# A change to a kernel

A Trainium2 kernel in raw Bass. Each change is traced through the code before it is run; then its result is given, and at the end why.

## The inputs

From the reference program:

~~~python
kernel_name = 'mk_conv_attn_hybrid_d2_conv_nhwc512_r4_12e8d4'
~~~

The reference program's inputs, by name, type and shape:

~~~text
x: float32 [8, 16, 16, 128]
L0_conv_Wf: float32 [128, 16]
L0_conv_bf: float32 [16]
L0_conv_Wg: float32 [128, 16]
L0_conv_bg: float32 [16]
L0_conv_Wh: float32 [128, 16]
L0_conv_bh: float32 [16]
L0_conv_Wv: float32 [16, 128]
L0_conv_bv: float32 [128]
L0_conv_gamma: float32 []
L1_attn_v: float32 [128, 1]
L1_attn_W1: float32 [128, 128]
L1_attn_W2: float32 [128, 128]
L1_attn_W3: float32 [128, 128]
L1_ffn_Wr: float32 [8, 128]
L1_ffn_br: float32 [8]
L1_ffn_W1: float32 [8, 128, 256]
L1_ffn_b1: float32 [8, 256]
L1_ffn_W2: float32 [8, 256, 128]
L1_ffn_b2: float32 [8, 128]
~~~

## The kernel

This version passes the check below. Parts that the changes do not touch are left out, as marked.

~~~python
from contextlib import ExitStack
import numpy as np
import concourse.bass as bass
from concourse import mybir
F32 = mybir.dt.float32
BF16 = mybir.dt.bfloat16
F16 = mybir.dt.float16
I32 = mybir.dt.int32
U32 = mybir.dt.uint32
ALU = mybir.AluOpType
ACT = mybir.ActivationFunctionType
AX_X = mybir.AxisListType.X
P = 128
B = 8
S = 256
D = 128
DH = 16
WIN = 5
OLD = WIN - 1
HALF = S // P
TS = 16
TILES = S // TS
E = 8
HID = 256
HH = HID // P
UNITS = E * HH
LEAD = 7
ACC_LAG = 11
W5 = WIN * B
W4 = OLD * B
HCOLS = (S + WIN) * B
STG = (TS + WIN) * B
B2_STEP = 14
EPS = 1e-5
WS = 64.0
NODES = 64
NODE_H = (np.log(22.0) - np.log(1e-8)) / (NODES - 1)
def node_constants():
    a = np.exp(np.log(1e-8) + NODE_H * np.arange(NODES)).astype(np.float32)
    h = np.float32(NODE_H)
    return a, h, float(np.sum(float(h) * np.tanh(a.astype(np.float64))))
def shape_constants():
    a, h, _ = node_constants()
    c = np.zeros((P, 2 * P + 1 + E + W4), np.float32)
    c[:, 0:P] = np.eye(P)
    c[0:NODES, P:2 * P] = h * np.float32(WS)
    c[NODES, P:2 * P] = 1.0
    c[0:NODES, 2 * P] = a / 2
    c[:, 2 * P + 1:2 * P + 1 + E] = np.arange(E)
    for j in range(OLD):
        c[:, 2 * P + 1 + E + j * B:2 * P + 1 + E + (j + 1) * B] = -np.log(OLD - j) * WS
    return c
def build(nc, x, Wf, bf, Wg, bg, Wh, bh, Wv, bv, gamma, v, W1, W2, W3, Wr, br, F1, b1, F2, b2, consts, out):
# ... lines 54 to 56 left out
    with ExitStack() as ctx:
        def sb(name, shape, dt=F32):
            return ctx.enter_context(nc.sbuf_tensor(name, shape, dt))
        def pair(name, shape, dt=F32):
            return [sb(f"{name}{i}", shape, dt) for i in range(2)]
        def sem(name):
            return ctx.enter_context(nc.semaphore(name))
        bank = [ctx.enter_context(nc.psum_tensor(f"bank{i}", [P, 512], F32)) for i in range(8)]
# ... lines 65 to 76 left out
        def parts(name, n):
            return [sb(f"{name}_{i}", [P, n], F16) for i in range(2)]
# ... lines 79 to 87 left out
        bvc = sb("bvc", [P, 1])
        wr_rows = sb("wr_rows", [E, D])
        wrT = sb("wrT", [P, E])
        brb = sb("brb", [P, E])
        f1 = sb("f1", [P, E, HID])
        f2 = sb("f2", [P, UNITS, D])
        b1_rows = sb("b1_rows", [UNITS, P])
        b1T = sb("b1T", [P, UNITS])
        b2s = sb("b2s", [E, D])
        neghalf = sb("neghalf", [P, HALF])
        x_tok = sb("x_tok", [P, B * HALF, D])
# ... lines 99 to 103 left out
        esum = pair("esum", [P, HALF])
        rsum = pair("rsum", [P, HALF])
        prob = pair("prob", [P, HALF, S])
        probT = pair("probT", [P, HALF, S])
        ctxT = pair("ctxT", [DH, S])
# ... lines 109 to 114 left out
        hn = pair("hn", [P, HALF, D])
        hT = sb("hT", [P, S + WIN, B])
        hp = [sb(f"hp{i}", [P, S + WIN, B], F16) for i in range(2)]
        hst = pair("hst", [P, STG])
        hpst = [pair(f"hpst{i}_", [P, STG], F16) for i in range(2)]
# ... lines 120 to 122 left out
        GF = pair("GF", [P, W4])
        Z = pair("Z", [NODES, W4])
        DE = pair("DE", [P, W5, 2])
        CC = pair("CC", [P, W5 + B, 2])
# ... lines 127 to 144 left out
        ul = sb("ul", [P, E])
        rl = sb("rl", [P, E])
        el = sb("el", [P, E])
        es = sb("es", [P, 1])
        ers = sb("ers", [P, 1])
        rprob = sb("rprob", [P, E])
        r2 = sb("r2", [P, E])
        comb = pair("comb", [P, E])
        combT = sb("combT", [E, P])
        hid = pair("hid", [P, P])
        psA = bank[0:2]
        psS = bank[2:4]
        psH = bank[4]
        psO = bank[5:7]
        psT = bank[7]
        def hidden(k, u):
            return (psA if k >= TILES and u % 2 else [psH] * 2)[0][:, 0:P]
        ld_cst, ld_w, ld_attn, ld_bias, ld_ffn = (sem(n) for n in ("ld_cst", "ld_w", "ld_attn", "ld_bias", "ld_ffn"))
        ld_x = [sem(f"ld_x{g}") for g in range(4)]
        prep = sem("prep")
        pads, init = sem("pads"), sem("init")
        xt_ps, xt_sb, xt_sb_act, fg_ps, f_sb, g_sb, hh_ps, hh_sb = (
            sem(n) for n in ("xt_ps", "xt_sb", "xt_sb_act", "fg_ps", "f_sb", "g_sb", "hh_ps", "hh_sb"))
        wt_ps, wt_sb = sem("wt_ps"), sem("wt_sb")
        sc_ps, mx_done, exp_done, rs_done, pn_done = (sem(n) for n in ("sc_ps", "mx_done", "exp_done", "rs_done", "pn_done"))
        pt_ps, pt_sb, cx_ps, cx_sb, o_ps, t1_done = (sem(n) for n in ("pt_ps", "pt_sb", "cx_ps", "cx_sb", "o_ps", "t1_done"))
        tk_ps, bst_done, bmv_done, bve_done, brs_done, bnm_done = (
            sem(n) for n in ("tk_ps", "bst_done", "bmv_done", "bve_done", "brs_done", "bnm_done"))
        pn_act_done = sem("pn_act_done")
        hn_done, ht_ps, ht_done = sem("hn_done"), sem("ht_ps"), sem("ht_done")
        hst_loaded = sem("hst_loaded")
        hpst_loaded = [sem(f"hpst_loaded{i}") for i in range(2)]
        h1_done, h2_done = sem("h1_done"), sem("h2_done")
        split, fsplit = sem("split"), sem("fsplit")
        projected = sem("projected")
        t1_ready = sem("t1_ready")
        tf_ready = sem("tf_ready")
        t2_ready = sem("t2_ready")
        score_ready = sem("score_ready")
        th_ready = sem("th_ready")
        crit_ready = sem("crit_ready")
        z_ready = sem("z_ready")
        r1_ready = sem("r1_ready")
        r2_ready = sem("r2_ready")
        g_ready = sem("g_ready")
        f_ready = sem("f_ready")
# ... lines 191 to 207 left out
        SPLITS = 4 * 2 + 2 + 2
        block = ctx.enter_context(nc.Block())
        def bc(ap, n=WIN):
            return ap.unsqueeze(1).to_broadcast([P, n, B])
        def in5(ap):
            return ap.rearrange("p (w b) -> p w b", b=B)
        def over_tiles(eng, tile):
            for k in range(2):
                tile(k, TS * k, TS, True)
            with eng.Fori(0, (TILES - 2) // 2) as p:
                base = p * (2 * TS)
                tile(2, base + 2 * TS, TS, True)
                tile(3, base + 3 * TS, TS, True)
            tile(TILES, TS * TILES, TS, False)
            tile(TILES + 1, TS * (TILES + 1), ACC_LAG, False)
        def experts_step(k, base, i, last):
            j, jb = k - 1, base - TS
            j2, jb2 = k - 2, base - 2 * TS
            has, has2 = j >= 0 and not last, j2 >= 0
            unit = expert = None
            if i >= LEAD and has:
                unit = (j % 2, jb, i - LEAD)
            if i < LEAD and has2:
                unit = (j2 % 2, jb2, i - LEAD + UNITS)
            if i >= ACC_LAG and (i - ACC_LAG) % 2 == 0 and has:
                expert = (j % 2, jb, (i - ACC_LAG) // 2)
            if i < ACC_LAG and (i - ACC_LAG) % 2 == 0 and has2 and (i + TS - ACC_LAG) // 2 < E:
                expert = (j2 % 2, jb2, (i + TS - ACC_LAG) // 2)
            return ((j % 2, jb) if has else None), unit, expert
        @block.sync
        def _(sp):
            sp.dma_start(cst[:, :], consts).then_inc(ld_cst, 16)
            for g in range(4):
                sp.dma_start(x_tok[:, 4 * g:4 * g + 4, :], x_tok_dram[:, 4 * g:4 * g + 4, :]).then_inc(ld_x[g], 16)
            for dst, src in ((w1[:, :], W1), (w2[:, :], W2), (w3[:, :], W3), (vcol[:, :], v)):
                sp.dma_start(dst, src).then_inc(ld_w, 16)
            sp.dma_start(brb[:, :], br.partition_broadcast(P)).then_inc(ld_ffn, 16)
            sp.dma_start(wr_rows[:, :], Wr).then_inc(ld_ffn, 16)
            sp.dma_start(b1_rows[:, :], b1.rearrange("e (u p) -> (e u) p", p=P)).then_inc(ld_ffn, 16)
            sp.dma_start(b2s[:, :], b2).then_inc(ld_ffn, 16)
            sp.dma_start(f1[:, :, :], F1.rearrange("e d h -> d e h")).then_inc(ld_ffn, 16)
            sp.dma_start(f2[:, :, :], F2.rearrange("e (u p) d -> p (e u) d", p=P)).then_inc(ld_ffn, 16)
            staged = [(hT, hst, hst_loaded)] + [(hp[i], hpst[i], hpst_loaded[i]) for i in range(2)]
            def load(m, base):
                for src, dst, done in staged:
                    flat = src[:, :, :].rearrange("p t b -> p (t b)")
                    sp.dma_start(dst[m % 2][:, :], flat[:, bass.ds(base * B, STG)]).then_inc(done, 16)
            def reload(m, base):
                sp.wait_ge(th_ready, base - TS + 1)
                load(m, base)
            def store(j, base):
                end = base + TS
                sp.wait_ge(acc_done, end)
                sp.wait_ge(b2_done, end)
                sp.dma_start(out_dram[:, bass.ds(base, TS), :], acc[j % 2][:, :]).then_inc(stored, 16)
            sp.wait_ge(ht_done, B)
            sp.wait_ge(pads, 3)
            sp.wait_ge(h2_done, B)
            load(2, 2 * TS)
            for _, _, done in staged:
                sp.wait_ge(done, 16)
            load(3, 3 * TS)
            with sp.Fori(0, (TILES - 4) // 2) as p:
                base = p * (2 * TS)
                for j in range(2):
                    store(j, base + j * TS)
                    reload(j, base + (j + 4) * TS)
            for j in range(TILES - 4, TILES):
                store(j, j * TS)
            sp.wait_ge(stored, (TILES + 1) * TS)
        @block.gpsimd
        def _(pool):
            for t in [hT] + hp:
                pool.memset(t[:, S:S + WIN, :], 0.0).then_inc(pads, 1)
            pool.memset(neghalf[:, :], -0.5).then_inc(pads, 1)
            pool.dma_start(bhc[:, :], bh.rearrange("(p o) -> p o", o=1)).then_inc(ld_bias, 16)
            pool.dma_start(bvc[:, :], bv.rearrange("(p o) -> p o", o=1)).then_inc(ld_bias, 16)
            pool.dma_start(gam[:, :], gamma.partition_broadcast(DH)).then_inc(ld_bias, 16)
            pool.memset(acc[1][:, :], 0.0).then_inc(stored, TS)
            pool.wait_ge(pads, 4)
            def second_part_h(b):
                pool.wait_ge(h1_done, b + 1)
                pool.wait_ge(ht_done, b + 1)
                pool.tensor_tensor(hp[1][:, 0:S, b], hT[:, 0:S, b], hp[0][:, 0:S, b], ALU.subtract).then_inc(h2_done, 1)
            for b in range(B):
                pool.wait_ge(bve_done, b + 1)
                pool.tensor_tensor(brs[b % 2][:, :], bve[b % 2][:, :], neghalf[:, :], ALU.pow).then_inc(brs_done, 1)
                if b >= 1:
                    second_part_h(b - 1)
            second_part_h(B - 1)
            pool.tensor_scalar(f1s[:, :], f1[:, :, :].rearrange("p e h -> p (e h)"), WS, None, ALU.mult).then_inc(fsplit, 1)
            pool.wait_ge(fsplit, 1)
            pool.tensor_copy(f1p[0][:, :], f1s[:, :]).then_inc(fsplit, 1)
            pool.wait_ge(fsplit, 2)
            pool.tensor_tensor(f1p[1][:, :], f1s[:, :], f1p[0][:, :], ALU.subtract).then_inc(fsplit, 1)
            def tile(k, base, steps, chain):
                early, _, _ = experts_step(k, base, 0, k > TILES)
                if early:
                    par, jb = early
                    pool.wait_ge(y_ready, jb + TS)
                    t1 = t1T[:, :, :].rearrange("p t b -> p (t b)")[:, bass.ds(jb * B, TS * B)]
                    pool.tensor_tensor(t2T[:, :, :].rearrange("p b t -> p t b"), in5(t1), ybuf[par][:, :, :], ALU.add
                                       ).then_inc(t2_done, TS)
                    pool.wait_ge(ve_done, jb + TS)
                    pool.tensor_tensor(mrs[:, :], mve[:, :], neghalf[:, 0:1], ALU.pow).then_inc(rstd_done, TS)
                    pool.wait_ge(rstd_done, jb + TS)
                    pool.wait_ge(copied, jb + TS)
                    pool.tensor_scalar(xn[:, :], acc[par][:, :], mmv[:, 0:1], mrs[:, 0:1], ALU.subtract, ALU.mult
                                       ).then_inc(xn_done, TS)
                    pool.wait_ge(ers_done, jb + TS)
                    pool.tensor_scalar(rprob[:, :], el[:, :], ers[:, 0:1], None, ALU.mult).then_inc(prob_done, TS)
                    pool.wait_ge(mask_done, jb + TS)
                    pool.wait_ge(prob_done, jb + TS)
                    pool.tensor_tensor(comb[par][:, :], rprob[:, :], mask[:, :], ALU.mult).then_inc(comb_done, TS)
            over_tiles(pool, tile)
        @block.scalar
        def _(act):
            act.dma_start(wfg[:, 0:DH], Wf).then_inc(ld_attn, 16)
            act.dma_start(wfg[:, 32:32 + DH], Wg).then_inc(ld_attn, 16)
            act.dma_start(bfg[0:DH, :], bf.rearrange("(p o) -> p o", o=1)).then_inc(ld_attn, 16)
            act.dma_start(bfg[32:32 + DH, :], bg.rearrange("(p o) -> p o", o=1)).then_inc(ld_attn, 16)
            act.dma_start(wh[:, :], Wh).then_inc(ld_attn, 16)
            act.dma_start(wv[:, :], Wv).then_inc(ld_attn, 16)
            for g in (1, 3):
                act.wait_ge(xt_ps, g + 1)
                act.copy(xT[:, 2 * g:2 * g + 2, :].rearrange("p b s -> p (b s)"), bank[g][:, :]).then_inc(xt_sb_act, 1)
            def copy_g(c):
                act.wait_ge(ld_attn, 16 * 6)
                act.wait_ge(fg_ps, c + 1)
                act.activation(gT[:, 2 * c:2 * c + 2, :].rearrange("p b s -> p (b s)"), bank[6 + c % 2][32:32 + DH, :],
                               ACT.Identity, bias=bfg[32:32 + DH, 0:1]).then_inc(g_sb, 1)
            def copy_hh():
                act.wait_ge(hh_ps, 1)
                act.copy(hh[:, :, :].rearrange("p i d -> p (i d)"), bank[4][:, 0:B * HALF * DH]).then_inc(hh_sb, 1)
            def exp_rows(b):
                act.wait_ge(mx_done, b + 1)
                if b >= 2:
                    act.wait_ge(pt_ps, b - 1)
                for u in range(HALF):
                    act.activation(prob[b % 2][:, u, :], bank[b % 2][:, u * S:(u + 1) * S], ACT.Exp,
                                   bias=nmax[b % 2][:, u:u + 1], accum_out=esum[b % 2][:, u:u + 1]).then_inc(exp_done, 1)
            def normalise_prob(b):
                act.wait_ge(rs_done, b + 1)
                act.activation(prob[b % 2][:, 1, :], prob[b % 2][:, 1, :], ACT.Copy, scale=rsum[b % 2][:, 1:2]
                               ).then_inc(pn_act_done, 1)
            def copy_probT(b):
                act.wait_ge(pt_ps, b + 1)
                if b >= 2:
                    act.wait_ge(cx_ps, b - 1)
                act.copy(probT[b % 2][:, :, :].rearrange("p j n -> p (j n)"), bank[2 + b % 2][:, :]).then_inc(pt_sb, 1)
            def normalise(b):
                act.wait_ge(bnm_done, b + 1)
                act.wait_ge(brs_done, b + 1)
                if b >= 2:
                    act.wait_ge(ht_ps, b - 1)
                for u in range(HALF):
                    act.activation(hn[b % 2][:, u, :], bank[6][:, u * P:(u + 1) * P], ACT.Identity,
                                   bias=bnm[b % 2][:, u:u + 1], scale=brs[b % 2][:, u:u + 1]).then_inc(hn_done, 1)
            def copy_hT(b):
                act.wait_ge(ht_ps, b + 1)
                act.copy(hp[0][:, 0:S, b], bank[7][:, 0:S]).then_inc(h1_done, 1)
                act.copy(hT[:, 0:S, b], bank[7][:, 0:S]).then_inc(ht_done, 1)
            copy_g(0)
            for i in range(B + 4):
                if i < 3:
                    copy_g(i + 1)
                if i < B:
                    exp_rows(i)
                    normalise_prob(i)
                if i == B:
                    act.wait_ge(prep, 2)
                    act.activation(ul[:, :], vrep[:, 0:E], ACT.Gelu)
                if i == 1:
                    copy_hh()
                if 0 <= i - 1 < B:
                    copy_probT(i - 1)
                if 0 <= i - 4 < B:
                    copy_hT(i - 4)
                if 0 <= i - 3 < B:
                    normalise(i - 3)
            def tanh_of_item(p):
                act.activation(Tp[0][p][:, :], psA[p][:, 0:W5], ACT.Tanh, scale=1 / WS).then_inc(t1_ready, 1)
                act.activation(Tf[p][:, :], psA[p][:, 0:W5], ACT.Tanh, scale=1 / WS).then_inc(tf_ready, 1)
            act.wait_ge(projected, 1)
            tanh_of_item(1)
            act.wait_ge(z_ready, 1)
            act.activation(GF[1][0:NODES, :], Z[1][:, :], ACT.Tanh, bias=half_nodes, scale=half_nodes).then_inc(f_ready, 1)
            def tile(k, base, steps, chain):
                for i in range(steps):
                    first = k == 0 and i == 0
                    n = base + i
                    p = (i - 1) % 2
                    early, unit, _ = experts_step(k, base, i, k > TILES)
                    if chain and not first:
                        act.wait_ge(projected, n + 1)
                        tanh_of_item(p)
                    if early:
# ... lines 405 to 408 left out
                        if i == 8:
                            act.wait_ge(dl_done, jb + TS)
                            act.activation(ul[:, :], dl[:, :], ACT.Tanh, scale=0.5).then_inc(ul_done, TS)
                    if chain and not first:
                        act.wait_ge(score_ready, n)
                        act.activation(th[p][:, 0:W4, 1], psS[p][:, 0:W4], ACT.Tanh, bias=-K0 / 2, scale=0.5 / WS
                                       ).then_inc(th_ready, 1)
                    if early and i == 1:
# ... lines 417 to 420 left out
                    if early and i == 8:
                        act.wait_ge(ul_done, jb + TS)
                        act.activation(rl[:, :], ul[:, :], ACT.Identity, bias=1.0, scale=-1.0).then_inc(rl_done, TS)
                    if chain and not first:
                        act.wait_ge(z_ready, n + 1)
                        act.activation(GF[p][0:NODES, :], Z[p][:, :], ACT.Tanh, bias=half_nodes, scale=half_nodes).then_inc(f_ready, 1)
                    if unit:
                        jp, jb, u = unit
                        act.wait_ge(up_ps, jb + u + 1)
                        act.activation(hid[u % 2][:, :], hidden(k, u), ACT.Gelu, bias=b1T[:, u:u + 1], scale=1 / WS
                                       ).then_inc(gelu_done, 1)
            over_tiles(act, tile)
        @block.tensor
        def _(pe):
            pe.wait_ge(ld_cst, 16)
            for g in range(4):
                pe.wait_ge(ld_x[g], 16)
# ... lines 438 to 440 left out
            def project_fg(c):
                pe.wait_ge((xt_sb, xt_sb_act)[c % 2], c // 2 + 1)
                if c == 0:
                    pe.wait_ge(ld_attn, 16 * 6)
                    pe.wait_ge(prep, 1)
                if c >= 2:
                    pe.wait_ge(f_sb, c - 1)
                    pe.wait_ge(g_sb, c - 1)
                pe.matmul(bank[6 + c % 2][0:48, :], wfg[:, :], xT[:, 2 * c:2 * c + 2, :].rearrange("p b s -> p (b s)"),
                          start=True, stop=True).then_inc(fg_ps, 1)
            def project_h():
                pe.wait_ge(xt_sb, 2)
                pe.wait_ge(xt_sb_act, 2)
                for t in range(B * HALF):
                    mm = pe.matmul(bank[4][:, t * DH:(t + 1) * DH],
                                   xT[:, t // HALF, (t % HALF) * P:(t % HALF + 1) * P], wh[:, :], start=True, stop=True)
                mm.then_inc(hh_ps, 1)
                pe.wait_ge(ld_ffn, 16 * 6)
                pe.transpose(bank[5][:, 0:E], wr_rows[:, :], ident[0:E, 0:E])
                pe.transpose(bank[5][:, 64:64 + UNITS], b1_rows[:, :], ident[0:UNITS, 0:UNITS]).then_inc(wt_ps, 1)
            def scores(b):
                pe.wait_ge(f_sb, b // 2 + 1)
                pe.wait_ge(g_sb, b // 2 + 1)
                if b < 2:
                    pe.wait_ge((xt_sb, xt_sb_act)[b], 1)
                if b >= 2:
                    pe.wait_ge(exp_done, 2 * (b - 1))
                for u in range(HALF):
                    mm = pe.matmul(bank[b % 2][:, u * S:(u + 1) * S], fT[:, b, u * P:(u + 1) * P], gT[:, b, :],
                                   start=True, stop=True)
                mm.then_inc(sc_ps, 1)
            def transpose_prob(b):
                pe.wait_ge(pn_done, b + 1)
                pe.wait_ge(pn_act_done, b + 1)
                if b >= 2:
                    pe.wait_ge(pt_sb, b - 1)
                for j in range(HALF):
                    for u in range(HALF):
                        mm = pe.transpose(bank[2 + b % 2][:, j * S + u * P:j * S + (u + 1) * P],
                                          prob[b % 2][:, u, j * P:(j + 1) * P], ident)
                mm.then_inc(pt_ps, 1)
            def context(b):
                pe.wait_ge(pt_sb, b + 1)
                pe.wait_ge(hh_sb, 1)
                if b >= 1:
                    pe.wait_ge(cx_sb, b)
                for j in range(HALF):
                    mm = pe.matmul(bank[4][0:DH, 0:S], hh[:, HALF * b + j, :], probT[b % 2][:, j, :],
                                   start=(j == 0), stop=(j == HALF - 1))
                mm.then_inc(cx_ps, 1)
            def project_out(b):
                pe.wait_ge(cx_sb, b + 1)
                pe.wait_ge(wt_sb, 1)
                if b >= 1:
                    pe.wait_ge(t1_done, b)
                pe.matmul(bank[5][:, 0:S], wv[:, :], ctxT[b % 2][:, :], start=True, stop=True).then_inc(o_ps, 1)
            def transpose_t1(b):
                pe.wait_ge(t1_done, b + 1)
                if b >= 1:
                    pe.wait_ge(hn_done, 2 * b)
                    pe.wait_ge(bst_done, 2 * b)
                for u in range(HALF):
                    mm = pe.transpose(bank[6][:, u * P:(u + 1) * P], t1T[:, u * P:(u + 1) * P, b], ident)
                mm.then_inc(tk_ps, 1)
            def transpose_h(b):
                pe.wait_ge(hn_done, 2 * (b + 1))
                if b >= 1:
                    pe.wait_ge(ht_done, b)
                for u in range(HALF):
                    mm = pe.transpose(bank[7][:, u * P:(u + 1) * P], hn[b % 2][:, u, :], ident)
                mm.then_inc(ht_ps, 1)
            project_fg(0)
            for i in range(B + 4):
                if i < 3:
                    project_fg(i + 1)
                if i < B:
                    scores(i)
                if 0 <= i - 3 < B:
                    project_out(i - 3)
                if 0 <= i - 2 < B:
                    context(i - 2)
                if 0 <= i - 3 < B:
                    transpose_t1(i - 3)
                if i == 0:
                    project_h()
                if 0 <= i - 1 < B:
                    transpose_prob(i - 1)
                if 0 <= i - 4 < B:
                    transpose_h(i - 4)
            pe.wait_ge(pads, 3)
            pe.wait_ge(h1_done, B)
            pe.wait_ge(h2_done, B)
            pe.wait_ge(exp_done, 2 * B)
            pe.wait_ge(split, SPLITS)
            PRODUCTS = [(0, 0), (1, 0), (0, 1)]
            ALL_PRODUCTS = PRODUCTS + [(1, 1)]
            def product(out, weight, data, start, stop, which=PRODUCTS):
                for n, (i, j) in enumerate(which):
                    mm = pe.matmul(out, weight[i], data[j], start=(start and n == 0),
                                   stop=(stop and n == len(which) - 1))
                return mm
            w2w, w3w, w13w, vw, nvw = ([t[:, :] for t in w] for w in (w2p, w3p, w13p, vp, nvp))
            def h_parts(k, i, steps):
                if k < 2:
                    return [hp[j][:, k * TS + i:k * TS + i + steps, :].rearrange("p t b -> p (t b)") for j in range(2)]
                return [hpst[j][k % 2][:, i * B:(i + steps) * B] for j in range(2)]
            product(psA[1][:, 0:W5], w2w, h_parts(0, 0, WIN), True, True).then_inc(projected, 1)
            def early_work(i, par, jb):
# ... lines 549 to 564 left out
                if i == 13:
                    pe.wait_ge(ct_done, jb + TS)
                    pe.matmul(psT[:, 0:P], combT[:, :], b2s[:, :], start=True, stop=True).then_inc(b2_ps, TS)
            def tile(k, base, steps, chain):
                for i in range(steps):
# ... lines 570 to 628 left out
        def _(dve):
            def split2(whole, to, done):
                dve.tensor_scalar(to[0][:, :], whole, WS, None, ALU.mult).then_inc(split, 1)
                dve.wait_ge(split, done + 1)
                dve.scalar_tensor_tensor(to[1][:, :], whole, WS, to[0][:, :], ALU.mult, ALU.subtract).then_inc(split, 1)
                return done + 2
            dve.memset(wfg[:, DH:32], 0.0).then_inc(prep, 1)
            for g in (0, 2):
                dve.wait_ge(xt_ps, g + 1)
                dve.tensor_copy(xT[:, 2 * g:2 * g + 2, :].rearrange("p b s -> p (b s)"), bank[g][:, :]).then_inc(xt_sb, 1)
            dve.wait_ge(ld_w, 16 * 4)
            dve.tensor_copy(vrep[:, :], vcol[:, 0:1].to_broadcast([P, P])).then_inc(prep, 1)
            dve.tensor_tensor(w13[:, :], w1[:, :], w3[:, :], ALU.add).then_inc(prep, 1)
            def copy_f(c):
                dve.wait_ge(ld_attn, 16 * 6)
                dve.wait_ge(fg_ps, c + 1)
                dve.tensor_scalar(fT[:, 2 * c:2 * c + 2, :].rearrange("p b s -> p (b s)"), bank[6 + c % 2][0:DH, :],
                                  bfg[0:DH, 0:1], None, ALU.add).then_inc(f_sb, 1)
            copy_f(0)
            def split_weights():
                dve.wait_ge(prep, 3)
                done = 0
                for whole, to in ((w2, w2p), (w3, w3p), (w13, w13p), (vrep, vp)):
                    done = split2(whole[:, :], to, done)
                dve.wait_ge(split, done)
                for i in range(2):
                    dve.tensor_scalar(nvp[i][:, :], vp[i][:, :], -1.0, None, ALU.mult).then_inc(split, 1)
                return done + 2
            def row_max(b):
                dve.wait_ge(sc_ps, b + 1)
                if b >= 2:
                    dve.wait_ge(exp_done, 2 * (b - 1))
                dve.tensor_reduce(nmax[b % 2][:, :], bank[b % 2][:, :].rearrange("p (u m) -> p u m", u=HALF),
                                  AX_X, ALU.max, negate=True).then_inc(mx_done, 1)
            def normalise_prob(b):
                dve.wait_ge(exp_done, 2 * (b + 1))
                dve.reciprocal(rsum[b % 2][:, :], esum[b % 2][:, :]).then_inc(rs_done, 1)
                dve.wait_ge(rs_done, b + 1)
                dve.tensor_scalar(prob[b % 2][:, 0, :], prob[b % 2][:, 0, :], rsum[b % 2][:, 0:1], None, ALU.mult
                                  ).then_inc(pn_done, 1)
            def context(b):
                dve.wait_ge(ld_bias, 16 * 3)
                dve.wait_ge(cx_ps, b + 1)
                if b >= 2:
                    dve.wait_ge(o_ps, b - 1)
                dve.tensor_scalar(ctxT[b % 2][:, :], bank[4][0:DH, 0:S], bhc[:, 0:1], gam[:, 0:1], ALU.add, ALU.mult
                                  ).then_inc(cx_sb, 1)
            def residual(b):
                dve.wait_ge(o_ps, b + 1)
                dve.scalar_tensor_tensor(t1T[:, :, b], bank[5][:, 0:S], bvc[:, 0:1], xT[:, b, :], ALU.add, ALU.add
                                         ).then_inc(t1_done, 1)
            def moments(b):
                dve.wait_ge(tk_ps, b + 1)
                for u in range(HALF):
                    dve.bn_stats(bst[b % 2][:, u, :], bank[6][:, u * P:(u + 1) * P]).then_inc(bst_done, 1)
                dve.wait_ge(bst_done, 2 * (b + 1))
                if b >= 2:
                    dve.wait_ge(bnm_done, b - 1)
                for u in range(HALF):
                    ins = dve.bn_aggr(bmv[b % 2][:, u, :], bst[b % 2][:, u, :])
                ins.then_inc(bmv_done, 1)
                dve.wait_ge(bmv_done, b + 1)
                if b >= 2:
                    dve.wait_ge(brs_done, b - 1)
                dve.tensor_scalar(bve[b % 2][:, :], bmv[b % 2][:, :, 1], EPS, None, ALU.add).then_inc(bve_done, 1)
            def shift(b):
                dve.wait_ge(brs_done, b + 1)
                if b >= 2:
                    dve.wait_ge(hn_done, 2 * (b - 1))
                dve.scalar_tensor_tensor(bnm[b % 2][:, :], bmv[b % 2][:, :, 0], -1.0, brs[b % 2][:, :], ALU.mult,
                                         ALU.mult).then_inc(bnm_done, 1)
            def initial_state():
                for q in range(2):
                    dve.memset(th[q][:, :, 0], 0.0).then_inc(init, 1)
                    dve.memset(th[q][:, W4:W5, 1], 1.0).then_inc(init, 1)
                    dve.memset(CC[q][:, :, :], 0.0).then_inc(init, 1)
                    dve.memset(GF[q][NODES:P, :], 0.0).then_inc(init, 1)
                    dve.memset(Z[q][:, :], 1.0).then_inc(z_ready if q == 1 else init, 1)
                dve.memset(Rp[0][0][:, :], 0.0).then_inc(r1_ready, 1)
                dve.memset(Rp[1][0][:, :], 0.0).then_inc(r2_ready, 1)
            for i in range(B + 4):
                if i < 3:
                    copy_f(i + 1)
                if i < B:
                    row_max(i)
                if 0 <= i - 3 < B:
                    residual(i - 3)
                if 0 <= i - 2 < B:
                    context(i - 2)
                if 0 <= i - 3 < B:
                    moments(i - 3)
                if i < B:
                    normalise_prob(i)
                if 0 <= i - 3 < B:
                    shift(i - 3)
                if i == 0:
                    done = split_weights()
                if i == 1:
                    dve.wait_ge(wt_ps, 1)
                    dve.tensor_copy(wrT[:, :], bank[5][:, 0:E]).then_inc(prep, 1)
                    dve.tensor_copy(b1T[:, :], bank[5][:, 64:64 + UNITS]).then_inc(wt_sb, 1)
                    dve.wait_ge(prep, 4)
                    split2(wrT[:, :], wrp, done)
                if i == B + 1:
                    initial_state()
            dve.wait_ge(init, 9)
            dve.tensor_copy(GF[1][NODES:P, :], g_init[NODES:P, :]).then_inc(g_ready, 1)
            dve.wait_ge(tf_ready, 1)
            dve.wait_ge(t1_ready, 1)
            dve.tensor_tensor(Tp[1][1][:, :], Tf[1][:, :], Tp[0][1][:, :], ALU.subtract).then_inc(t2_ready, 1)
            dve.wait_ge(ht_done, B)
            dve.tensor_copy(ybuf[0][:, 0, :], hT[:, 0, :]).then_inc(y_ready, 1)
            for side, ready in ((0, d_ready), (1, e_ready)):
                dve.tensor_scalar(DE[0][:, :, side].rearrange("p (w b) -> p w b", b=B), bc(hT[:, 0, :]), 0.5, None,
                                  ALU.mult).then_inc(ready, 1)
            def early_work(i, par, jb, other):
                n = jb + TS
# ... lines 746 to 748 left out
                if i == 2:
                    dve.wait_ge(stats, n)
                    dve.bn_aggr(mmv[:, :], mst[:, :]).then_inc(aggr, TS)
                    dve.wait_ge(aggr, n)
                    dve.tensor_scalar(mve[:, :], mmv[:, 1:2], EPS, None, ALU.add).then_inc(ve_done, TS)
                if i == 5:
                    dve.wait_ge(xnT_done, n)
                    dve.tensor_tensor(xnT[1][par][:, :], psT[:, 0:P], xnT[0][par][:, :], ALU.subtract
                                      ).then_inc(xnT2_done, TS)
                if i == 6:
                    dve.wait_ge(lg_ps, n)
                    dve.scalar_tensor_tensor(lg[:, :], psT[:, 0:E], 1 / WS, brb[:, :], ALU.mult, ALU.add
                                             ).then_inc(lg_done, TS)
                    dve.wait_ge(lg_done, n)
                    dve.max(top[:, :], lg[:, :]).then_inc(top_done, TS)
                if i == 7:
                    dve.wait_ge(top_done, n)
                    dve.max_index(topi[:, :], top[:, :], lg[:, :]).then_inc(topi_done, TS)
                    dve.tensor_scalar(dl[:, :], lg[:, :], top[:, 0:1], None, ALU.subtract).then_inc(dl_done, TS)
                if i == 8:
                    dve.wait_ge(topi_done, n)
                    dve.tensor_copy(topf[:, :], topi[:, :]).then_inc(topf_done, TS)
                    dve.wait_ge(topf_done, n)
                    dve.tensor_scalar(mask0[:, :], iota8, topf[:, 0:1], None, ALU.is_equal).then_inc(m0_done, TS)
                if i == 9:
                    dve.wait_ge(rl_done, n)
                    dve.reciprocal(r2[:, :], rl[:, :]).then_inc(r2_done, TS)
                    other()
                    dve.wait_ge(r2_done, n)
                    dve.scalar_tensor_tensor(el[:, :], ul[:, :], 1.0, r2[:, :], ALU.add, ALU.mult).then_inc(el_done, TS)
                    dve.wait_ge(m0_done, n)
                    dve.scalar_tensor_tensor(mask[:, :], iota8, topf[:, 1:2], mask0[:, :], ALU.is_equal, ALU.add
# ... lines 781 to 793 left out
            def mix(p, a, b):
                flat = [t[p][:, a:b, :].rearrange("p c two -> p (c two)") for t in (CC, th, DE)]
                return dve.tensor_tensor_scan(flat[0], flat[1], flat[2], 0.0, ALU.mult, ALU.add)
            def halves(to, frm, side, by):
                return dve.scalar_tensor_tensor(DE[to][:, :, side].rearrange("p (w b) -> p w b", b=B),
                                                CC[frm][:, B:W5 + B, 1].rearrange("p (w b) -> p w b", b=B), by,
                                                bc(yh[:, :]), ALU.mult, ALU.add)
            def add_expert(par, jb, e):
                dve.wait_ge(down_ps, jb + 2 * (e + 1))
                if e == 0:
                    dve.wait_ge(comb_done, jb + TS)
                    dve.wait_ge(copied, jb + TS)
                else:
                    dve.wait_ge(acc_done, jb + 2 * e)
                if e == (B2_STEP + 1 - ACC_LAG) // 2:
                    dve.wait_ge(b2_done, jb + TS)
                dve.scalar_tensor_tensor(acc[par][:, :], psO[e % 2][:, 0:D], comb[par][:, e:e + 1], acc[par][:, :],
                                         ALU.mult, ALU.add).then_inc(acc_done, 2)
            def tile(k, base, steps, chain):
                for i in range(steps):
# ... lines 814 to 816 left out
                    if chain and not (k == 0 and i == 0):
                        dve.wait_ge(tf_ready, n + 1)
                        dve.tensor_tensor(Tp[1][p][:, :], Tf[p][:, :], Tp[0][p][:, :], ALU.subtract
                                          ).then_inc(t2_ready, 1)
                        if not (k == 0 and i == 1):
                            halves(p, q, 1, 0.5).then_inc(e_ready, 1)
                    def other():
                        if expert:
                            add_expert(*expert)
# ... lines 826 to 829 left out
                    if chain and not (k == 0 and i == 0):
# ... lines 831 to 834 left out
                        dve.scalar_tensor_tensor(Z[p][:, 0:W4 - B], th[p][0:NODES, B:W4, 1], -1.0,
                                                 th[p][0:NODES, B:W4, 1], ALU.mult, ALU.max).then_inc(z_ready, 1)
                        attended = CC[p][:, 0:B, 1]
                        dve.wait_ge(crit_ready, n)
                        dve.tensor_scalar(Rp[0][q][:, :], attended, 0.0, None, ALU.max).then_inc(r1_ready, 1)
                        dve.tensor_scalar(GF[p][NODES:P, 0:W4 - B], psS[p][NODES:P, B:W4], -K0 * WS, 0.0, ALU.add, ALU.min
                                          ).then_inc(g_ready, 1)
                        dve.wait_ge(r1_ready, n + 1)
                        dve.scalar_tensor_tensor(Rp[1][q][:, :], attended, 0.0, Rp[0][q][:, :], ALU.max, ALU.subtract
                                                 ).then_inc(r2_ready, 1)
                        if i == 0 and k > 1:
                            dve.wait_ge(hst_loaded, base - TS)
                        h = hT[:, k * TS + i, :] if k < 2 else hst[k % 2][:, i * B:(i + 1) * B]
                        y = ybuf[k % 2][:, i, :]
                        dve.scalar_tensor_tensor(y, attended, 0.0, h, ALU.max, ALU.add
                                                 ).then_inc(y_ready, 1)
                        mix(p, B, W5).then_inc(c_ready, 1)
                        dve.wait_ge(y_ready, n + 1)
                        dve.tensor_scalar(yh[:, :], y, 0.5, None, ALU.mult).then_inc(yh_ready, 1)
                        dve.wait_ge(c_ready, n)
                        dve.wait_ge(yh_ready, n)
                        halves(q, p, 0, -0.5).then_inc(d_ready, 1)
            over_tiles(dve, tile)
_INS = ["x", "L0_conv_Wf", "L0_conv_bf", "L0_conv_Wg", "L0_conv_bg", "L0_conv_Wh", "L0_conv_bh", "L0_conv_Wv",
        "L0_conv_bv", "L0_conv_gamma", "L1_attn_v", "L1_attn_W1", "L1_attn_W2", "L1_attn_W3", "L1_ffn_Wr",
        "L1_ffn_br", "L1_ffn_W1", "L1_ffn_b1", "L1_ffn_W2", "L1_ffn_b2"]
def kernel(**inputs):
# ... lines 862 to 867 left out
    for name in _INS:
        a = _np.ascontiguousarray(inputs[name])
        arrays[f"in_{name}_dram"] = a
        args.append(nc.dram_tensor(f"in_{name}_dram", a.shape, _mybir.dt.from_np(a.dtype), kind="ExternalInput").ap())
    c = shape_constants()
    arrays["shape_constants_dram"] = c
    args.append(nc.dram_tensor("shape_constants_dram", c.shape, F32, kind="ExternalInput").ap())
    args.append(nc.dram_tensor("out_0_dram", (8, 16, 16, 128), F32, kind="ExternalOutput").ap())
# ... lines 876 to 879 left out
~~~

## The check

Each version is built for the chip and then run in the instruction-level simulator with its race detector on. The run must end, and the outputs must be finite and agree with the reference within bounds. A version can fail by a data race, a semaphore race, a deadlock, NaN or inf, wrong values, a read of memory that it has not written, or a refusal by the build. The simulator fills memory that was never written with NaN and refuses most reads of bytes that still belong to an earlier tile.

## Change 1, to the kernel above

~~~diff
--- before.py
+++ after.py
@@ -159,7 +159,8 @@
         psT = bank[7]
         def hidden(k, u):
             return (psA if k >= TILES and u % 2 else [psH] * 2)[0][:, 0:P]
-        ld_cst, ld_w, ld_attn, ld_bias, ld_ffn = (sem(n) for n in ("ld_cst", "ld_w", "ld_attn", "ld_bias", "ld_ffn"))
+        ld_cst, ld_w, ld_attn, ld_bias, ld_rows, ld_ffn = (
+            sem(n) for n in ("ld_cst", "ld_w", "ld_attn", "ld_bias", "ld_rows", "ld_ffn"))
         ld_x = [sem(f"ld_x{g}") for g in range(4)]
         prep = sem("prep")
         pads, init = sem("pads"), sem("init")
@@ -170,7 +171,6 @@
         pt_ps, pt_sb, cx_ps, cx_sb, o_ps, t1_done = (sem(n) for n in ("pt_ps", "pt_sb", "cx_ps", "cx_sb", "o_ps", "t1_done"))
         tk_ps, bst_done, bmv_done, bve_done, brs_done, bnm_done = (
             sem(n) for n in ("tk_ps", "bst_done", "bmv_done", "bve_done", "brs_done", "bnm_done"))
-        pn_act_done = sem("pn_act_done")
         hn_done, ht_ps, ht_done = sem("hn_done"), sem("ht_ps"), sem("ht_done")
         hst_loaded = sem("hst_loaded")
         hpst_loaded = [sem(f"hpst_loaded{i}") for i in range(2)]
@@ -241,10 +241,10 @@
                 sp.dma_start(x_tok[:, 4 * g:4 * g + 4, :], x_tok_dram[:, 4 * g:4 * g + 4, :]).then_inc(ld_x[g], 16)
             for dst, src in ((w1[:, :], W1), (w2[:, :], W2), (w3[:, :], W3), (vcol[:, :], v)):
                 sp.dma_start(dst, src).then_inc(ld_w, 16)
-            sp.dma_start(brb[:, :], br.partition_broadcast(P)).then_inc(ld_ffn, 16)
-            sp.dma_start(wr_rows[:, :], Wr).then_inc(ld_ffn, 16)
-            sp.dma_start(b1_rows[:, :], b1.rearrange("e (u p) -> (e u) p", p=P)).then_inc(ld_ffn, 16)
-            sp.dma_start(b2s[:, :], b2).then_inc(ld_ffn, 16)
+            sp.dma_start(brb[:, :], br.partition_broadcast(P)).then_inc(ld_rows, 16)
+            sp.dma_start(wr_rows[:, :], Wr).then_inc(ld_rows, 16)
+            sp.dma_start(b1_rows[:, :], b1.rearrange("e (u p) -> (e u) p", p=P)).then_inc(ld_rows, 16)
+            sp.dma_start(b2s[:, :], b2).then_inc(ld_rows, 16)
             sp.dma_start(f1[:, :, :], F1.rearrange("e d h -> d e h")).then_inc(ld_ffn, 16)
             sp.dma_start(f2[:, :, :], F2.rearrange("e (u p) d -> p (e u) d", p=P)).then_inc(ld_ffn, 16)
             staged = [(hT, hst, hst_loaded)] + [(hp[i], hpst[i], hpst_loaded[i]) for i in range(2)]
@@ -285,16 +285,10 @@
             pool.dma_start(gam[:, :], gamma.partition_broadcast(DH)).then_inc(ld_bias, 16)
             pool.memset(acc[1][:, :], 0.0).then_inc(stored, TS)
             pool.wait_ge(pads, 4)
-            def second_part_h(b):
-                pool.wait_ge(h1_done, b + 1)
-                pool.wait_ge(ht_done, b + 1)
-                pool.tensor_tensor(hp[1][:, 0:S, b], hT[:, 0:S, b], hp[0][:, 0:S, b], ALU.subtract).then_inc(h2_done, 1)
             for b in range(B):
                 pool.wait_ge(bve_done, b + 1)
                 pool.tensor_tensor(brs[b % 2][:, :], bve[b % 2][:, :], neghalf[:, :], ALU.pow).then_inc(brs_done, 1)
-                if b >= 1:
-                    second_part_h(b - 1)
-            second_part_h(B - 1)
+            pool.wait_ge(ld_ffn, 16 * 2)
             pool.tensor_scalar(f1s[:, :], f1[:, :, :].rearrange("p e h -> p (e h)"), WS, None, ALU.mult).then_inc(fsplit, 1)
             pool.wait_ge(fsplit, 1)
             pool.tensor_copy(f1p[0][:, :], f1s[:, :]).then_inc(fsplit, 1)
@@ -346,10 +340,6 @@
                 for u in range(HALF):
                     act.activation(prob[b % 2][:, u, :], bank[b % 2][:, u * S:(u + 1) * S], ACT.Exp,
                                    bias=nmax[b % 2][:, u:u + 1], accum_out=esum[b % 2][:, u:u + 1]).then_inc(exp_done, 1)
-            def normalise_prob(b):
-                act.wait_ge(rs_done, b + 1)
-                act.activation(prob[b % 2][:, 1, :], prob[b % 2][:, 1, :], ACT.Copy, scale=rsum[b % 2][:, 1:2]
-                               ).then_inc(pn_act_done, 1)
             def copy_probT(b):
                 act.wait_ge(pt_ps, b + 1)
                 if b >= 2:
@@ -373,7 +363,6 @@
                     copy_g(i + 1)
                 if i < B:
                     exp_rows(i)
-                    normalise_prob(i)
                 if i == B:
                     act.wait_ge(prep, 2)
                     act.activation(ul[:, :], vrep[:, 0:E], ACT.Gelu)
@@ -455,7 +444,7 @@
                     mm = pe.matmul(bank[4][:, t * DH:(t + 1) * DH],
                                    xT[:, t // HALF, (t % HALF) * P:(t % HALF + 1) * P], wh[:, :], start=True, stop=True)
                 mm.then_inc(hh_ps, 1)
-                pe.wait_ge(ld_ffn, 16 * 6)
+                pe.wait_ge(ld_rows, 16 * 4)
                 pe.transpose(bank[5][:, 0:E], wr_rows[:, :], ident[0:E, 0:E])
                 pe.transpose(bank[5][:, 64:64 + UNITS], b1_rows[:, :], ident[0:UNITS, 0:UNITS]).then_inc(wt_ps, 1)
             def scores(b):
@@ -471,7 +460,6 @@
                 mm.then_inc(sc_ps, 1)
             def transpose_prob(b):
                 pe.wait_ge(pn_done, b + 1)
-                pe.wait_ge(pn_act_done, b + 1)
                 if b >= 2:
                     pe.wait_ge(pt_sb, b - 1)
                 for j in range(HALF):
@@ -506,6 +494,7 @@
                 pe.wait_ge(hn_done, 2 * (b + 1))
                 if b >= 1:
                     pe.wait_ge(ht_done, b)
+                    pe.wait_ge(h2_done, b)
                 for u in range(HALF):
                     mm = pe.transpose(bank[7][:, u * P:(u + 1) * P], hn[b % 2][:, u, :], ident)
                 mm.then_inc(ht_ps, 1)
@@ -516,17 +505,17 @@
                 if i < B:
                     scores(i)
                 if 0 <= i - 3 < B:
-                    project_out(i - 3)
+                    transpose_t1(i - 3)
                 if 0 <= i - 2 < B:
                     context(i - 2)
-                if 0 <= i - 3 < B:
-                    transpose_t1(i - 3)
+                if 0 <= i - 4 < B:
+                    transpose_h(i - 4)
                 if i == 0:
                     project_h()
                 if 0 <= i - 1 < B:
                     transpose_prob(i - 1)
-                if 0 <= i - 4 < B:
-                    transpose_h(i - 4)
+                if 0 <= i - 2 < B:
+                    project_out(i - 2)
             pe.wait_ge(pads, 3)
             pe.wait_ge(h1_done, B)
             pe.wait_ge(h2_done, B)
@@ -664,8 +653,10 @@
                 dve.wait_ge(exp_done, 2 * (b + 1))
                 dve.reciprocal(rsum[b % 2][:, :], esum[b % 2][:, :]).then_inc(rs_done, 1)
                 dve.wait_ge(rs_done, b + 1)
-                dve.tensor_scalar(prob[b % 2][:, 0, :], prob[b % 2][:, 0, :], rsum[b % 2][:, 0:1], None, ALU.mult
-                                  ).then_inc(pn_done, 1)
+                for u in range(HALF):
+                    ins = dve.tensor_scalar(prob[b % 2][:, u, :], prob[b % 2][:, u, :], rsum[b % 2][:, u:u + 1], None,
+                                            ALU.mult)
+                ins.then_inc(pn_done, 1)
             def context(b):
                 dve.wait_ge(ld_bias, 16 * 3)
                 dve.wait_ge(cx_ps, b + 1)
@@ -697,6 +688,11 @@
                     dve.wait_ge(hn_done, 2 * (b - 1))
                 dve.scalar_tensor_tensor(bnm[b % 2][:, :], bmv[b % 2][:, :, 0], -1.0, brs[b % 2][:, :], ALU.mult,
                                          ALU.mult).then_inc(bnm_done, 1)
+            def second_part_h(b):
+                dve.wait_ge(ht_ps, b + 1)
+                dve.wait_ge(h1_done, b + 1)
+                dve.wait_ge(ht_done, b + 1)
+                dve.tensor_tensor(hp[1][:, 0:S, b], bank[7][:, 0:S], hp[0][:, 0:S, b], ALU.subtract).then_inc(h2_done, 1)
             def initial_state():
                 for q in range(2):
                     dve.memset(th[q][:, :, 0], 0.0).then_inc(init, 1)
@@ -712,15 +708,17 @@
                 if i < B:
                     row_max(i)
                 if 0 <= i - 3 < B:
-                    residual(i - 3)
+                    moments(i - 3)
                 if 0 <= i - 2 < B:
                     context(i - 2)
-                if 0 <= i - 3 < B:
-                    moments(i - 3)
                 if i < B:
                     normalise_prob(i)
                 if 0 <= i - 3 < B:
                     shift(i - 3)
+                if 0 <= i - 2 < B:
+                    residual(i - 2)
+                if 0 <= i - 4 < B:
+                    second_part_h(i - 4)
                 if i == 0:
                     done = split_weights()
                 if i == 1:
~~~

### Trace

1. Hunks in order.
 - Semaphores: `ld_rows` is new and `pn_act_done` is gone.
 - SP: four small loads now increment `ld_rows`; `f1` and `f2` stay on `ld_ffn`.
 - Pool: `second_part_h` is removed and `wait_ge(ld_ffn, 16 * 2)` added before `f1s`.
 - ACT: `normalise_prob` is removed.
 - PE: `project_h` waits `ld_rows` 64; `transpose_prob` loses a wait; `transpose_h` (bank 7) gains `h2_done`. The loop is reordered and `project_out` runs at i-2.
 - DVE: normalises both halves of `prob`; takes `second_part_h`, reading bank 7. `moments` precedes `context`; `residual` runs at i-2.

2. Load counts. `ld_rows` gets 4 x 16 = 64, the value PE waits for. `ld_ffn` gets 2 x 16 = 32, the value Pool waits for. Both waits take the full total, so no partial sum of several DMAs can meet them; the Trainium skill's DMA page warns about exactly such intermediate values. `wr_rows` and `b1_rows` are covered for the PE transposes. `brb` reaches DVE through `wt_ps`, which DVE waits for at i=1. `b2s` is read by PE, which waited itself. `f1` is read by Pool after its own wait.

3. Who orders the reads of `f2`, formerly covered by PE's wait for 96? Its readers lie in left-out lines. Any consumer ordered after `fsplit` inherits Pool's wait for 32, which includes `f2`. The printed lines show no reader without such an order, and the verdict does not use the unseen ones.

4. Does Pool lose an order with `second_part_h`? The write is `brs[b % 2]` under `wait_ge(bve_done, b + 1)`; earlier readers are ACT `normalise(b-2)` and DVE `shift(b-2)`. Formerly Pool's wait for `h1_done` also covered ACT. For b=2: `bve_done` 3 comes from `moments(2)`, which waited `tk_ps` 3. That comes from `transpose_t1(2)`, which waited `hn_done` 4, so `normalise(0)` and `normalise(1)` are complete. `moments(2)` also waits `bnm_done` 1, so `shift(0)` is complete. For b=7, `hn_done` 14 covers `normalise(5)`. Closed by `pe.wait_ge(hn_done, 2 * b)`.

5. `prob` handling. DVE waits `exp_done` 2(b+1), computes `rsum`, waits `rs_done` b+1, then scales u=0 and u=1 with `pn_done` on the second. The VectorE queue is strict FIFO, and the two scalings touch disjoint halves; completion of the second follows the first. PE reads after `pn_done` b+1. ACT rewrites `prob[b % 2]` for b+2 only after `pt_ps` b+1, hence after PE's reads and DVE's writes. `esum[b % 2]` is rewritten by ACT after the same `pt_ps`, which follows the reciprocal. `rsum` now has only DVE users, and its next write, at b+2, stands behind DVE's wait for `exp_done` 2(b+3), which ACT gives only after `pt_ps` b+1, hence after `pn_done` b+1 and the read.

6. Bank 7. `transpose_h(b)` writes; ACT reads it twice (`h1_done`, `ht_done`); DVE waits `ht_ps`, `h1_done`, `ht_done` all b+1, then reads it. So ACT and DVE never read the bank together. `transpose_h(b+1)` waits `ht_done` b+1 and `h2_done` b+1. After the loop PE waits `h2_done` 8 before reusing it. The first use, `transpose_h(0)` at i=4, follows `project_fg(3)`, whose readers finish at trip 2: `scores(4)` waited `exp_done` 6, and `exp_rows(2)` stands behind `copy_g(3)`; `copy_f(3)` precedes `residual(0)`, whose `t1_done` PE has waited for. The operand is fp32 PSUM with one fp16 SBUF input, output to SBUF: one PSUM tensor input, which the PSUM page allows VectorE. The value equals `hT`, an unscaled copy of that bank, so `hp[1]` is unchanged.

7. Banks 5 and 6. `project_out(0)` now comes at i=2 and waits `wt_sb` 1, incremented at DVE i=1 after both bank 5 copies. Later ones wait `t1_done` b, the last bank 5 reader. `ctxT[b % 2]` is rewritten after `o_ps` b-1. `transpose_t1(0)` at i=3 overwrites bank 6 from `project_fg(2)`: `t1_done` 1 follows `copy_f(2)` on DVE, and `scores(3)` waited `exp_done` 4, behind `copy_g(2)` on ACT. `bvc` is loaded before `residual(0)`, because `context(0)` in the same DVE trip waits `ld_bias` 48 first.

8. Does the new order deadlock? Trip 2: PE does `scores(2)`, `context(0)` (`pt_sb` 1 from ACT trip 1), `transpose_prob(1)` (`pn_done` 2 from DVE trip 1), then `project_out(0)`, needing `cx_sb` 1. DVE trip 2 needs `fg_ps` 4, `sc_ps` 3 and `cx_ps` 1, all issued earlier by PE, so `cx_sb` comes. DVE's `normalise_prob(2)` needs `exp_done` 6, whose ACT trip needs `mx_done` 3 and earlier PE work. Then `residual(0)` gets `o_ps` 1.

9. Trip 5: `transpose_t1(2)` needs `t1_done` 3 and `hn_done` 4, from DVE and ACT trip 4. `context(3)` needs `pt_sb` 4 from ACT trip 4. `transpose_h(1)` needs `hn_done` 4, `ht_done` 1 and `h2_done` 1, all trip 4. `transpose_prob(4)` needs `pn_done` 5 from DVE trip 4. `project_out(3)` needs `cx_sb` 4, in DVE trip 5 behind `row_max(5)`, `moments(2)` and `context(3)`, whose PE sources all precede it. DVE's `second_part_h(1)` needs ACT's `copy_hT(1)`, which waits on `pt_ps` 5 and `ht_ps` 2, both earlier in PE trip 5.

10. Tail: `residual(7)` at i=9, `moments(7)` and `shift(7)` at i=10, ACT `normalise(7)` at i=10, `transpose_h(7)` and `second_part_h(7)` at i=11 with `h2_done` 8. SP and PE then proceed. No cycle appears.

11. `hp[1]` pads are written by Pool on columns S onward, disjoint from DVE's 0:S, and PE waits `pads` 3. `t1T` is written only by `residual`, earlier than before, and its readers wait `t1_done` or a later DVE increment.

12. No fault follows from the steps. The riskiest new access is DVE's read of bank 7 beside ACT's reads and PE's next write; `dve.wait_ge(ht_done, b + 1)` and `pe.wait_ge(h2_done, b)` close it. The removed Pool wait on `brs` is closed through `hn_done`. Residual doubt rests on left-out readers of `f2`. The forecast is a pass.

Verdict before the run: it passes the check (chance of passing: 88 in 100).

### Result

The version passed the check.

## Why change 1 passed

A near version deadlocked:

~~~text
DeadlockException: Deadlock detected!
simulate(): machine quiescent with 23 timeline(s) still parked — deadlock:
  core 0 I-1280: parked on SemWait { wait: SyncWait { sync_type: semaphore, id: 140, ant_name: Some("hn_done"), wait_mode: sem_ge_imm, wait_value: Some(2), wait_reg: None }, receive_overhead_ns: 12 }
  core 0 I-173: parked on SemWait { wait: SyncWait { sync_type: semaphore, id: 136, ant_name: Some("bve_done"), wait_mode: sem_ge_imm, wait_value: Some(2), wait_reg: None }, receive_overhead_ns: 35 }
[cut]
~~~

From that version to this one (the hunks that bear on the fault; 9 others are left out):

~~~diff
--- before.py
+++ after.py
@@ -340,8 +341,4 @@
                     act.activation(prob[b % 2][:, u, :], bank[b % 2][:, u * S:(u + 1) * S], ACT.Exp,
                                    bias=nmax[b % 2][:, u:u + 1], accum_out=esum[b % 2][:, u:u + 1]).then_inc(exp_done, 1)
-            def normalise_prob(b):
-                act.wait_ge(rs_done, b + 1)
-                act.activation(prob[b % 2][:, 1, :], prob[b % 2][:, 1, :], ACT.Copy, scale=rsum[b % 2][:, 1:2]
-                               ).then_inc(pn_act_done, 1)
             def copy_probT(b):
                 act.wait_ge(pt_ps, b + 1)
@@ -362,12 +359,9 @@
                 act.copy(hT[:, 0:S, b], bank[7][:, 0:S]).then_inc(ht_done, 1)
             copy_g(0)
-            for i in range(B + 5):
+            for i in range(B + 4):
                 if i < 3:
                     copy_g(i + 1)
-                if 0 <= i - 5 < B:
-                    copy_hT(i - 5)
                 if i < B:
                     exp_rows(i)
-                    normalise_prob(i)
                 if i == B:
                     act.wait_ge(prep, 2)
@@ -375,8 +369,10 @@
                 if i == 1:
                     copy_hh()
-                if 0 <= i - 4 < B:
-                    normalise(i - 4)
                 if 0 <= i - 1 < B:
                     copy_probT(i - 1)
+                if 0 <= i - 4 < B:
+                    copy_hT(i - 4)
+                if 0 <= i - 3 < B:
+                    normalise(i - 3)
             def tanh_of_item(p):
                 act.activation(Tp[0][p][:, :], psA[p][:, 0:W5], ACT.Tanh, scale=1 / WS).then_inc(t1_ready, 1)
@@ -510,15 +506,15 @@
                     scores(i)
                 if 0 <= i - 3 < B:
-                    project_out(i - 3)
+                    transpose_t1(i - 3)
                 if 0 <= i - 2 < B:
                     context(i - 2)
-                if 0 <= i - 3 < B:
-                    transpose_t1(i - 3)
+                if 0 <= i - 4 < B:
+                    transpose_h(i - 4)
                 if i == 0:
                     project_h()
                 if 0 <= i - 1 < B:
                     transpose_prob(i - 1)
-                if 0 <= i - 4 < B:
-                    transpose_h(i - 4)
+                if 0 <= i - 2 < B:
+                    project_out(i - 2)
             pe.wait_ge(pads, 3)
             pe.wait_ge(h1_done, B)
@@ -704,21 +703,21 @@
                 dve.memset(Rp[0][0][:, :], 0.0).then_inc(r1_ready, 1)
                 dve.memset(Rp[1][0][:, :], 0.0).then_inc(r2_ready, 1)
-            for i in range(B + 5):
+            for i in range(B + 4):
                 if i < 3:
                     copy_f(i + 1)
                 if i < B:
                     row_max(i)
-                if 0 <= i - 4 < B:
-                    shift(i - 4)
                 if 0 <= i - 3 < B:
-                    residual(i - 3)
+                    moments(i - 3)
                 if 0 <= i - 2 < B:
                     context(i - 2)
-                if 0 <= i - 3 < B:
-                    moments(i - 3)
                 if i < B:
                     normalise_prob(i)
-                if 0 <= i - 5 < B:
-                    second_part_h(i - 5)
+                if 0 <= i - 3 < B:
+                    shift(i - 3)
+                if 0 <= i - 2 < B:
+                    residual(i - 2)
+                if 0 <= i - 4 < B:
+                    second_part_h(i - 4)
                 if i == 0:
                     done = split_weights()
~~~

The place where the near version broke is the loop from PE's `transpose_t1(1)` through ACT and DVE. In trip 4 `transpose_t1(1)` waits `hn_done` 2, which `normalise(0)` gives.

In the near version ACT ran `normalise(i - 4)`, so `normalise(0)` stood in trip 4 behind `normalise_prob(4)`, which waits `rs_done` 5. DVE gives that in its own `normalise_prob(4)`, behind `moments(1)`, which waits `tk_ps` 2, and that comes from `transpose_t1(1)`: a closed ring. The message fits: the wait on `hn_done` 2 is likely PE's, and `bve_done` 2 is Pool's at b=1, starved because `moments(1)` never finished.

In this version `normalise(i - 3)` puts `normalise(0)` in ACT trip 3. Its inputs, `shift(0)` and `brs_done` 1, come from DVE trip 3 and Pool b=0, none needing `transpose_t1(1)`. ACT's wait on `rs_done` is gone as well, which removes a second edge of the ring. The starting kernel also had `normalise(i - 3)`, which kept it clear although `normalise_prob` still ran on ACT. The rule comes from the code: each engine's stream meets its waits in order, so a wait must not stand before work that its own producer needs. Each edge removed alone is not run.

On a chip. No chip run of this version is shown, and a pass in the simulator leaves that open.

The trace in hindsight. Step 9 decided it: "`transpose_t1(2)` needs `t1_done` 3 and `hn_done` 4, from DVE and ACT trip 4" is the edge on which the near version stuck, one item later, and it closes one trip early. Step 9 leaves out `bst_done` 4 for the same instruction; `moments(1)` in DVE trip 4 supplies it. Step 3 rested on left-out readers of `f2`; the pass settles that doubt for the simulator only. Step 12 named bank 7 as the riskiest access, while the near run broke on the `hn_done` ring.

To carry over. When stages of a loop pipelined across engines move to another trip, follow each wait to the trip that supplies it, and check that no earlier wait in the supplier's stream depends on the waiting instruction. Here `hn_done` is supplied one trip before `transpose_t1` asks for it.
